# A change to a kernel

A Trainium2 kernel in Tile for eight cores. Each change is traced through the code before it is run; then its result is given, and at the end why.

## The inputs

From the reference program:

~~~python
kernel_name = 'mk_recurrent_d2_jaxref_r8_5a699d'
~~~

The reference program's inputs, by name, type and shape, before any split over the cores:

~~~text
L0_attn_x: bfloat16 [1, 1024, 256]
L0_attn_wq: bfloat16 [256, 256]
L0_attn_wk: bfloat16 [256, 64]
L0_attn_wv: bfloat16 [256, 64]
L0_attn_wo: bfloat16 [256, 256]
L0_ffn_gate: bfloat16 [256, 32]
L0_ffn_gate_up_proj: bfloat16 [32, 256, 192]
L0_ffn_down_proj: bfloat16 [32, 96, 256]
L1_attn_W_qkv: bfloat16 [256, 8192]
L1_attn_W_z: bfloat16 [256, 4096]
L1_attn_W_b: bfloat16 [256, 32]
L1_attn_W_a: bfloat16 [256, 32]
L1_attn_conv_w: bfloat16 [8192, 4]
L1_attn_dt_bias: bfloat16 [32]
L1_attn_A_log: bfloat16 [32]
L1_attn_norm_w: bfloat16 [128]
L1_attn_W_out: bfloat16 [4096, 256]
L1_ffn_Wr: bfloat16 [256, 8]
L1_ffn_Wg: bfloat16 [8, 256, 176]
L1_ffn_Wu: bfloat16 [8, 256, 176]
L1_ffn_Wd: bfloat16 [8, 176, 256]
~~~

## The kernel

This version passes the check below. Parts that the changes do not touch are left out, as marked.

~~~python
import itertools
import numpy as np
import ml_dtypes
import concourse.bass as bass
import concourse.tile as tile
from concourse import mybir
from concourse.kernels.custom_comms.mesh import tile_mesh_allgather_device, tile_mesh_alltoall_device
F32, BF, F16 = mybir.dt.float32, mybir.dt.bfloat16, mybir.dt.float16
ACTF = mybir.ActivationFunctionType
ALU = mybir.AluOpType
AX = mybir.AxisListType
GROUPS = [list(range(8))]
SH = ("core_a", "core_b", "hbm")
_DBG = False
NYA = 6
NPREP = 6
WIN = 8
STAG = 2
RIGHT = "right"
import contextlib
MS = contextlib.nullcontext
def input_shard_spec():
    return {
        "L1_attn_W_z": (None, SH),
        "L1_attn_W_b": (None, SH),
        "L1_attn_W_a": (None, SH),
        "L1_attn_dt_bias": (SH,),
        "L1_attn_A_log": (SH,),
        "L1_attn_W_out": (SH, None),
    }
# ... lines 31 to 71 left out
def kernel(tc, ins, outs):
# ... lines 73 to 77 left out
    def dump(name, ap):
        if _DBG:
            d = nc.dram_tensor("dbg_" + name, list(ap.shape), ap.dtype)
            nc.sync.dma_start(out=d.ap() if hasattr(d, "ap") and callable(d.ap) else d[:], in_=ap)
    with tc.sbuf_pool(name="per", bufs=1) as per:
        P = lambda shape, dt, name: per.tile(shape, dt, name=name)
# ... lines 84 to 114 left out
        PW = lambda shape, dt, name: W2.tile(shape, dt, name=name)
        def prefetch():
            W = {}
            def ld(name, shape, dt=BF):
                W[name] = (P if name in ("mlow", "nmup", "m1", "lvm") else PW)(shape, dt, name)
                return W[name]
# ... lines 121 to 158 left out
        def derived(W):
            g = nc.gpsimd
            hpf = W["hpf"] = P([128, 2, 4], F32, "hpf")
            g.tensor_copy(out=hpf[:, 0, :], in_=W["hp"][:, 0, :])
            nc.scalar.activation(out=hpf[:, 1, :], in_=W["hp"][:, 1, :], func=ACTF.Exp)
            W["onesf"] = P([128, 128], F32, "onesf")
            g.memset(W["onesf"][:], 1.0)
# ... lines 166 to 181 left out
        XN = PW([128, 2, 1024], F16, "XN")
# ... lines 183 to 185 left out
        with tc.sbuf_pool(name="l0", bufs=1) as l0:
            L = lambda shape, dt, name: l0.tile(shape, dt, name=name)
# ... lines 188 to 196 left out
            W = prefetch()
# ... lines 198 to 217 left out
            KT = L([128, 2, 1024], F16, "KT")
            QT = L([128, 2, 4, 4, 32], F16, "QT")
# ... lines 220 to 227 left out
            pc = psB.tile([128, 416], F32, name="pc", tag="p2", bufs=2)
# ... lines 229 to 233 left out
            for k in range(2):
                pt = psB.tile([128, 8, 128], BF, name="pt", tag="pg", bufs=2)
# ... lines 236 to 239 left out
            pt = psB.tile([128, 2, 128], BF, name="pt2", tag="pg", bufs=2)
# ... lines 241 to 243 left out
            pq = psB.tile([128, 288], F32, name="pq", tag="p2", bufs=2)
# ... lines 245 to 247 left out
            for b2 in range(2):
                pk = psB.tile([128, 4, 128], F32, name="pk", tag="p2", bufs=2)
# ... lines 250 to 271 left out
            for g in range(2):
                pt = psB.tile([128, 4, 128], F16, name="pt3", tag="pg", bufs=2)
# ... lines 274 to 276 left out
                pt = psB.tile([128, 8, 128], F16, name="pt4", tag="pg", bufs=2)
# ... lines 278 to 289 left out
            nc.vector.tensor_scalar(out=nm0[:], in0=t8[:, 0:1], scalar1=-1.0, scalar2=None, op0=ALU.mult)
            nc.scalar.activation(out=ex[:], in_=lg[:], func=ACTF.Exp, bias=nm0[:, 0:1])
            nc.vector.scalar_tensor_tensor(out=rw[:], in0=lg[:], scalar=t8[:, 3:4], in1=ex[:], op0=ALU.is_ge, op1=ALU.mult, accum_out=rs[:])
            nc.vector.reciprocal(out=ri[:], in_=rs[:])
# ... lines 294 to 308 left out
            with tc.sbuf_pool(name="att", bufs=3) as att, tc.sbuf_pool(name="moe", bufs=3) as mo:
                pt = psB.tile([128, 2, 128], F16, name="ptx", tag="misc")
# ... lines 311 to 313 left out
                bank = lambda shape, name, tag: psB.tile(shape, F32, name=name, tag=tag, bufs=1 if tag == "misc" else 2)
# ... lines 315 to 338 left out
                def max_rows(g):
# ... lines 340 to 344 left out
                    pm = psB.tile([16, 128], F16, name="pm", tag="misc")
# ... lines 346 to 348 left out
                    pn = psB.tile([128, 4, 128], F32, name="pn", tag="misc")
# ... lines 350 to 355 left out
                def pass2(g, tags):
                    po = psB.tile([128, 4, 128], F32, name="po", tag="acc")
                    pend = None
                    n = 0
                    def pv(kv2, offs, pT):
                        for j, oo in offs:
                            for kk in range(2):
                                kv = kv2 * 2 + kk
                                nq = 16 * (8 - j)
                                nc.tensor.matmul(po[32 * kv:32 * kv + 32, :, 16 * j:128], vA[:, j, g * 4 + kv, :],
                                                 pT[kk][:, oo:oo + 4 * nq].rearrange("p (r q) -> p r q", r=4),
                                                 start=(j == 0), stop=(j == 4))
                    for grp in ((0,), (1, 7), (2, 6), (3, 5), (4,)):
                        for kv2 in range(2):
                            ps = [bank([128, 512], "s2", tags[(n + i_) % len(tags)]) for i_ in range(2)]
                            n += 2
                            pT = [att.tile([128, 512], F16, name="pT", bufs=6) for _ in range(2)]
# ... lines 373 to 384 left out
                            for kk in range(2):
                                for j, oo in offs:
                                    nq = 16 * (8 - j)
                                    ov = ps[kk][:, oo:oo + 4 * nq].rearrange("p (r q) -> p r q", r=4)
                                    nc.tensor.matmul(ov[:, :, 0:16], eyeb[:], mask2[:].unsqueeze(1).to_broadcast([128, 4, 16]), start=False, stop=(j == grp[-1]))
                                nc.scalar.activation(out=pT[kk][:, 0:o], in_=ps[kk][:, 0:o], func=ACTF.Exp)
                            if pend:
                                pv(*pend)
# ... lines 393 to 397 left out
                def out_rows(g):
                    py = psB.tile([128, 4, 4, 32], F32, name="py", tag="misc")
                    for r in range(4):
                        nc.tensor.transpose(py[:, r, :, :].rearrange("p a b -> p (a b)"), oT[:, g, r, :], eyef[:])
                    nc.vector.reciprocal(out=li[:, g, :, :], in_=py[:, :, :, 8])
                    nc.vector.tensor_tensor(out=y[:, g * 4:(g + 1) * 4, :, :].rearrange("p kv r d -> p r kv d"), in0=py[:, :, :, 0:8],
                                            in1=li[:, g, :, :].unsqueeze(3).to_broadcast([128, 4, 4, 8]), op=ALU.mult)
                gS = L([128, 32, 96], F32, "gS")
                uS = L([128, 32, 96], F32, "uS")
                def gate_up():
                    for e2 in range(16):
                        e = 2 * e2
                        pg = bank([128, 2, 192], "pg", "pg")
                        for k in range(2):
                            nc.tensor.matmul(pg[:].rearrange("p a b -> p (a b)"), xnT[:, k, :], gu[:, k, e:e + 2, :].rearrange("p a b -> p (a b)"), start=(k == 0), stop=(k == 1))
                        nc.scalar.copy(out=gS[:, e:e + 2, :], in_=pg[:, :, 0:96])
                        nc.scalar.copy(out=uS[:, e:e + 2, :], in_=pg[:, :, 96:192])
                        yield
                def silu_gate():
                    for i in range(2):
                        es = slice(16 * i, 16 * i + 16)
                        nc.scalar.activation(out=gS[:, es, :], in_=gS[:, es, :], func=ACTF.Silu)
                    for i in range(4):
                        es = slice(8 * i, 8 * i + 8)
                        nc.gpsimd.tensor_tensor(out=gS[:, es, :], in0=gS[:, es, :], in1=rw[:, es].unsqueeze(2).to_broadcast([128, 8, 96]), op=ALU.mult)
                        nc.gpsimd.tensor_tensor(out=hh[:, es, :], in0=gS[:, es, :], in1=uS[:, es, :], op=ALU.mult)
                def down():
                    hv = hh[:].rearrange("p e f -> p (e f)")
                    for k8 in range(6):
                        pt = psB.tile([128, 4, 128], F16, name="pth", tag="pg", bufs=2)
# ... lines 428 to 433 left out
                    for k in range(24):
                        nc.tensor.matmul(pd[:], hT[:, k, :], dn[:, k, :], start=(k == 0), stop=(k == 23))
                        if k % 8 == 7:
                            yield
                    nc.scalar.activation(out=gs[:], in_=pd[:], func=ACTF.Silu)
                    yield
                def run(*gens):
                    gens = list(gens)
                    while gens:
                        for g_ in list(gens):
                            try:
                                next(g_)
                            except StopIteration:
                                gens.remove(g_)
                def warm(tag, n):
                    wt = psB.tile([128, 512], F32, name="wt", tag=tag, bufs=1 if tag == "acc" else 2)
                    for _ in range(n):
                        nc.tensor.matmul(wt[:], eyeb[:], xT[:, 0, 0:512], start=True, stop=True)
                def chain2(g_):
                    for _ in g_:
                        yield next(g_, None)
# ... lines 455 to 487 left out
                pt = psB.tile([128, 2, 128], F16, name="pty", tag="misc")
# ... lines 489 to 491 left out
                psS = psB.tile([128, 256], F32, name="psS", tag="misc")
# ... lines 493 to 500 left out
                    dump("mx", mx[:])
                    dump("s0", sL[:])
                nc.vector.tensor_tensor(out=gs[:], in0=psS[:], in1=gs[:], op=ALU.mult)
                nc.vector.tensor_tensor(out=x1[:], in0=gs[:], in1=xo[:], op=ALU.add)
                dump("x1", x1[:])
                s6 = L([128, 6], F32, "s6")
                m2 = L([128, 2], F32, "m2")
                nc.vector.bn_stats(out=s6[:], in_=x1[:])
                nc.vector.bn_aggr(out=m2[:], in_=s6[:])
                ve = L([128, 1], F32, "ve")
                r1 = L([128, 1], F32, "r1")
                nc.vector.tensor_scalar(out=ve[:], in0=m2[:, 1:2], scalar1=1e-5, scalar2=None, op0=ALU.add)
                nc.gpsimd.tensor_tensor(out=r1[:], in0=ve[:], in1=phalf[:, 0:1], op=ALU.pow)
                xn1 = L([128, 256], F32, "xn1")
                xh = L([128, 256], F16, "xh")
                xl = L([128, 256], F16, "xl")
                nc.vector.tensor_scalar(out=xn1[:], in0=x1[:], scalar1=m2[:, 0:1], scalar2=r1[:, 0:1], op0=ALU.subtract, op1=ALU.mult)
                nc.vector.tensor_copy(out=xh[:], in_=xn1[:])
                nc.vector.tensor_tensor(out=xl[:], in0=xn1[:], in1=xh[:], op=ALU.subtract)
                xlT = L([128, 2, 128], F16, "xlT")
                pt = psB.tile([128, 4, 128], F16, name="ptn", tag="misc")
                for k in range(2):
                    nc.tensor.transpose(pt[:, k, :], xh[:, k * 128:(k + 1) * 128], eyeh[:])
                    nc.tensor.transpose(pt[:, 2 + k, :], xl[:, k * 128:(k + 1) * 128], eyeh[:])
                nc.vector.tensor_copy(out=xn1T[:], in_=pt[:, 0:2, :])
                nc.scalar.copy(out=xlT[:], in_=pt[:, 2:4, :])
                wr = W["wr"]
                pr = psB.tile([128, 8], F32, name="pr", tag="pg", bufs=2)
                for k in range(2):
                    nc.tensor.matmul(pr[:], xn1T[:, k, :], wr[:, k, :], start=(k == 0), stop=False)
                for k in range(2):
                    nc.tensor.matmul(pr[:], xlT[:, k, :], wr[:, k, :], start=False, stop=(k == 1))
                lg1 = L([128, 8], F32, "lg1")
                u8 = L([128, 8], F32, "u8")
                ex1 = L([128, 8], F32, "ex1")
                rs1 = L([128, 1], F32, "rs1")
                nc.vector.tensor_copy(out=lg1[:], in_=pr[:])
                nc.vector.max(out=u8[:], in_=lg1[:])
                nc.vector.tensor_scalar(out=rs1[:], in0=u8[:, 0:1], scalar1=-1.0, scalar2=None, op0=ALU.mult)
                nc.scalar.activation(out=ex1[:], in_=lg1[:], func=ACTF.Exp, bias=rs1[:, 0:1])
                rs2 = L([128, 1], F32, "rs2")
                nc.vector.scalar_tensor_tensor(out=rw1[:], in0=lg1[:], scalar=u8[:, 1:2], in1=ex1[:], op0=ALU.is_ge, op1=ALU.mult, accum_out=rs2[:])
                nc.vector.reciprocal(out=rs2[:], in_=rs2[:])
                nc.vector.tensor_scalar(out=rw1[:], in0=rw1[:], scalar1=rs2[:, 0:1], scalar2=None, op0=ALU.mult)
            pscm.__exit__(None, None, None)
        l1cm = tc.sbuf_pool(name="l1", bufs=1)
        l1 = l1cm.__enter__()
        P = lambda shape, dt, name: l1.tile(shape, dt, name=name)
        qkvT = P([128, 8, 1024], BF, "qkvT")
        zsT = P([128, 4, 1024], BF, "zsT")
        sqq = P([128, 2, 1024], BF, "sqq")
        eo = P([128, 5, 8, 4], F32, "eo")
        kb = P([128, 2, 8, 4], BF, "kb")
        YA = P([128, NYA, 256], BF, "YA")
        YZ = P([128, 8 - NYA, 256], BF, "YZ")
        epsq = P([128, 1], F32, "epsq")
        nc.vector.memset(epsq[:], 1.28e-10)
        W["Yb"] = [[P([128, 4, 128], BF, f"Yb{i}_{l}") for l in range(6)] if i != 2 else None for i in range(NPREP)]
        Yb2 = P([128, 6, 4, 128], BF, "Yb2")
        W["Yb"][2] = [Yb2[:, l] for l in range(6)]
        c2cm = tc.sbuf_pool(name="cvp", bufs=1)
        c2 = c2cm.__enter__()
        P = lambda shape, dt, name: c2.tile(shape, dt, name=name)
        V, A_, G = nc.vector, nc.scalar, nc.gpsimd
        mm = nc.tensor.matmul
        tile_mesh_allgather_device(tc, X1[:].rearrange("p r k t -> p r (k t)"), xn1T[:].rearrange("p k t -> p (k t)"), "R p f -> S p R f", replica_groups=GROUPS)
        ab = P([128, 8, 8], F32, "ab")
        hpf = W["hpf"]
        w1 = P([128, 8, 8], F32, "w1")
        w2 = P([128, 8, 8], F32, "w2")
        w3 = P([128, 8, 8], F32, "w3")
        gt = P([128, 4, 8], F32, "gt")
        gcl = P([128, 4, 8], F32, "gcl")
        ea = P([128, 5, 8, 4], F32, "ea")
        gc = P([128, 4, 8], F32, "gc")
        lss = P([128, 8, 2], F32, "lss")
        gT3 = P([96, 2, 128], BF, "gT3")
        gcT = P([32, 2, 128], F32, "gcT")
        gr1 = P([32, 2, 128], F32, "gr1")
        g1b = P([32, 2, 128], BF, "g1b")
        g2b = P([32, 2, 128], BF, "g2b")
        gbounce = [nc.dram_tensor(f"gbounce{i}", [96, 128], BF) for i in range(2)]
        fl = lambda a: a[:].rearrange("p a b -> p (a b)")
        hc = lambda a: a[:].rearrange("p c h -> p h c")
        eps6 = P([128, 1], F32, "eps6")
        V.memset(eps6[:], 1e-6)
        for k, eng in enumerate((V, V)):
            xnc = eng.tensor_copy(out=XN[:, k, :].rearrange("p (b c q) -> p b c q", b=8, c=8), in_=X1[:, :, k, :].rearrange("p c (b q) -> p b c q", b=8))
        with tc.psum_pool(name="psD", bufs=2) as psD, tc.sbuf_pool(name="cv", bufs=2) as cv:
            h1 = P([128, 8, 176], F16, "h1")
            h1T = P([128, 11, 128], F16, "h1T")
            for e2 in range(4):
                pgg = psD.tile([128, 2, 176], F32, name="pgg", tag="m1")
                puu = psD.tile([128, 2, 176], F32, name="puu", tag="m2", bufs=3)
                for ptile, w in ((pgg, W["wg"]), (puu, W["wu"])):
                    for k in range(2):
                        mm(ptile[:].rearrange("p a b -> p (a b)"), xn1T[:, k, :], w[:, k, 2 * e2:2 * e2 + 2, :].rearrange("p a b -> p (a b)"), start=(k == 0), stop=(k == 1))
                sg = cv.tile([128, 2, 176], F32, name="sg1")
                A_.activation(out=sg[:], in_=pgg[:], func=ACTF.Silu)
                sw = cv.tile([128, 2, 176], F32, name="sw1")
                swi = G.tensor_tensor(out=sw[:], in0=sg[:], in1=rw1[:, 2 * e2:2 * e2 + 2].unsqueeze(2).to_broadcast([128, 2, 176]), op=ALU.mult)
                with tc.issue_after((xnc if e2 >= 2 else swi).ins):
                    V.tensor_tensor(out=h1[:, 2 * e2:2 * e2 + 2, :], in0=sw[:], in1=puu[:], op=ALU.mult)
            pa = psD.tile([128, 8, 8], F32, name="pa", tag="m1")
            for ch in range(8):
                for k in range(2):
                    mm(pa[:, ch, :], XN[:, k, ch * 128:(ch + 1) * 128], W["wab"][:, k, :], start=(k == 0), stop=(k == 1))
            V.tensor_copy(out=ab[:], in_=pa[:])
            def splits(i, pT_):
                V.tensor_copy(out=gcT[:, i], in_=pT_)
                V.tensor_copy(out=g1b[:, i], in_=gcT[:, i])
                V.tensor_tensor(out=gr1[:, i], in0=gcT[:, i], in1=g1b[:, i], op=ALU.subtract)
                V.tensor_copy(out=g2b[:, i], in_=gr1[:, i])
                V.tensor_copy(out=gT3[0:32, i, :], in_=g1b[:, i])
                V.tensor_copy(out=gT3[32:64, i, :], in_=g2b[:, i])
                V.tensor_tensor(out=gT3[64:96, i, :], in0=gr1[:, i], in1=g2b[:, i], op=ALU.subtract)
                nc.sync.dma_start(out=gbounce[i][:, :], in_=gT3[:, i])
                nc.sync.dma_start(out=W["LD" if i else "L24"][12:24, :, :], in_=gbounce[i][:, :].rearrange("(q c) t -> q c t", c=8))
            def gates():
                V.tensor_tensor(out=w1[:, 0:4], in0=ab[:, :, 0:4].rearrange("p c h -> p h c"), in1=hpf[:, 0, :].unsqueeze(2).to_broadcast([128, 4, 8]), op=ALU.add)
                V.tensor_scalar(out=w1[:, 4:8], in0=ab[:, :, 4:8].rearrange("p c h -> p h c"), scalar1=-1.0, scalar2=None, op0=ALU.mult)
                V.tensor_scalar(out=w2[:], in0=w1[:], scalar1=-1.0, scalar2=None, op0=ALU.mult)
                V.tensor_tensor(out=w2[:], in0=w2[:], in1=w1[:], op=ALU.min)
                A_.activation(out=w2[:], in_=w2[:], func=ACTF.Exp)
                A_.activation(out=w3[:], in_=w2[:], func=ACTF.Ln, bias=1.0)
                yield
                gu_ = cv.tile([128, 8, 8], F32, name="gu_")
                V.tensor_scalar(out=gu_[:], in0=w2[:], scalar1=-0.5, scalar2=1.0, op0=ALU.mult, op1=ALU.add)
                V.tensor_tensor(out=gu_[:], in0=gu_[:], in1=w2[:], op=ALU.mult)
                V.tensor_tensor(out=w3[:], in0=w3[:], in1=gu_[:], op=ALU.max)
                V.scalar_tensor_tensor(out=w3[:], in0=w1[:], scalar=0.0, in1=w3[:], op0=ALU.max, op1=ALU.add)
                yield
                V.tensor_tensor(out=gt[:], in0=w3[:, 0:4], in1=hpf[:, 1, :].unsqueeze(2).to_broadcast([128, 4, 8]), op=ALU.mult)
                V.tensor_scalar(out=gt[:], in0=gt[:], scalar1=-1.0, scalar2=-100.0, op0=ALU.mult, op1=ALU.max)
                yield
                pgt = psD.tile([128, 192], F32, name="pg", tag="m3", bufs=1)
                pg = pgt[:, 0:64].rearrange("p (a b) -> p a b", a=2)
                mm(pg[:, 0, :], W["utri"][:], fl(gt), start=True, stop=True)
                mm(pg[:, 1, :], W["onesf"][:], fl(gt), start=True, stop=True)
                pT_ = pgt[0:32, 64:192]
                mm(pT_, fl(gt), W["utri"][:], start=True, stop=True)
                yield
                splits(0, pT_)
                gb = gbounce[0][:, :].rearrange("(k h c) t -> k h c t", k=3, h=4)
                for h in range(4):
                    nc.sync.dma_start(out=W["R24"][h:12:4, :, h, :], in_=gb[:, h, :, :])
                yield
                V.tensor_copy(out=fl(gc), in_=pg[:, 0, :])
                V.tensor_copy(out=ea[:, 0].rearrange("p c h -> p h c"), in_=pg[:, 1, :].rearrange("p (h c) -> p h c", h=4))
                V.tensor_tensor(out=ea[:, 1], in0=ea[:, 0], in1=gc[:].rearrange("p h c -> p c h"), op=ALU.subtract)
                yield
            def late():
                nc.scalar.preload_act_table_set("natural_log_exp_and_others")
                A_.activation(out=lss[:], in_=pss[:], func=ACTF.Ln, bias=eps6[:, 0:1])
                lk = lss[:, :, :].unsqueeze(3).to_broadcast([128, 8, 2, 2])
                kr2 = lambda ap: ap.rearrange("p c (k r) -> p c k r", k=2)
                spb = w3[:, 4:8].rearrange("p h c -> p c h")
                lk4 = cv.tile([128, 8, 4], F32, name="lk4")
                lnr = cv.tile([128, 8, 4], F32, name="lnr")
                V.tensor_copy(out=kr2(lk4[:]), in_=lk)
                V.scalar_tensor_tensor(out=lnr[:], in0=lk4[:], scalar=-1.0, in1=spb, op0=ALU.mult, op1=ALU.subtract)
                V.tensor_tensor(out=gcl[:], in0=lnr[:].rearrange("p c h -> p h c"), in1=gc[:], op=ALU.add)
                V.tensor_copy(out=ea[:, 2].rearrange("p c h -> p h c"), in_=gcl[:])
                V.scalar_tensor_tensor(out=ea[:, 3], in0=lk4[:], scalar=-0.5, in1=spb, op0=ALU.mult, op1=ALU.subtract)
                yield
                pT_ = psD.tile([32, 128], F32, name="pT2_", tag="m3", bufs=1)
                nc.tensor.transpose(pT_[:], fl(gcl), eyef[:])
                splits(1, pT_[:])
                yield
            pss = psD.tile([128, 8, 2], F32, name="pss", tag="m5", bufs=1)
            def conv():
                mxs = {}
                def project(t, n):
                    if n == 0:
                        mxs[t] = cv.tile([128, 1032], BF, name="mixed")
                        G.memset(mxs[t][:, 0:8], 0.0)
                    pp = psD.tile([128, 512], F32, name="pp", tag="m1")
                    for k in range(2):
                        mm(pp[:], W["wqkv"][:, k, t * 128:(t + 1) * 128], XN[:, k, 512 * n:512 * n + 512], start=(k == 0), stop=(k == 1))
                    V.tensor_copy(out=mxs[t][:, 8 + 512 * n:520 + 512 * n], in_=pp[:])
                for n in range(2):
                    project(0, n)
                    yield
                for t in range(8):
                    for n in range(2):
                        if t < 7:
                            project(t + 1, n)
                            yield
                        mx_ = mxs[t]
                        pv = psD.tile([128, 512], F32, name="pv", tag="m2", bufs=3)
                        for i in range(4):
                            mm(pv[:], W["dg"][:, t, i, :], mx_[:, 5 + i + 512 * n:517 + i + 512 * n], start=(i == 0), stop=(i == 3))
                        A_.activation(out=qkvT[:, t, 512 * n:512 * n + 512], in_=pv[:], func=ACTF.Silu)
                        yield
                    if 3 <= t <= 4:
                        for ch in range(8):
                            mm(pss[:, ch, t - 3:t - 2], sq[:, ch * 128:(ch + 1) * 128], onesb[:, 0:1], start=True, stop=True)
                    if t == 4:
                        yield "ss"
                    if t < 2:
                        V.scalar_tensor_tensor(out=sqq[:, t, :], in0=qkvT[:, t, :], scalar=128 * 1.28e-4, in1=qkvT[:, t, :], op0=ALU.mult, op1=ALU.mult)
                    elif t < 4:
                        sq = cv.tile([128, 1024], BF, name="sq")
                        V.tensor_tensor(out=sq[:], in0=qkvT[:, t, :], in1=qkvT[:, t, :], op=ALU.mult)
                        yield
            def zt():
                for h in range(4):
                    for n in range(2):
                        pz = psD.tile([128, 512], F32, name="pz", tag="m4", bufs=1)
                        for k in range(2):
                            mm(pz[:], W["wz"][:, k, h * 128:(h + 1) * 128], XN[:, k, 512 * n:512 * n + 512], start=(k == 0), stop=(k == 1))
                        A_.activation(out=zsT[:, h, 512 * n:512 * n + 512], in_=pz[:], func=ACTF.Silu)
                        yield
            def moe_down():
                h1v = h1[:].rearrange("p e f -> p (e f)")
                for k4 in range(3):
                    with tc.issue_after(xnc.ins):
                        n = min(4, 11 - 4 * k4)
                        pt = psD.tile([128, 4, 128], F16, name="pt5", tag="m4", bufs=1)
                        for k in range(n):
                            kk = k4 * 4 + k
                            nc.tensor.transpose(pt[:, k, :], h1v[:, kk * 128:(kk + 1) * 128], eyeh[:])
                        V.tensor_copy(out=h1T[:, 4 * k4:4 * k4 + n, :], in_=pt[:, 0:n, :])
                    yield
                with tc.issue_after(xnc.ins):
                    pd = psD.tile([128, 256], F32, name="pd1", tag="m4", bufs=1)
                    for k in range(11):
                        mm(pd[:], h1T[:, k, :], W["wd"][:, k, :], start=(k == 0), stop=(k == 10))
                    A_.activation(out=G1[:], in_=pd[:], func=ACTF.Silu)
                dump("g1", G1[:])
                yield
            mscm = tc.manual_schedule(engines={mybir.EngineType.Activation})
            mscm.__enter__()
            tc.keep_in_program_order(nc.scalar.preload_act_table_set("natural_log_exp_and_others"))
            gg = gates()
            next(gg)
            cc = conv()
            for i, _ in enumerate(gg):
                next(cc)
            zz = itertools.chain(moe_down(), zt())
            n = 0
            ll = late()
            for x in cc:
                n += 1
                if n % 2 == 0:
                    next(zz, None)
                if x == "ss":
                    next(ll)
                    next(cc)
                    next(ll)
            for _ in zz:
                pass
            with tc.issue_after(swi.ins):
                for i in range(NPREP):
                    for l in range(6):
                        nc.gpsimd.tensor_copy(out=W["Yb"][i][l][:], in_=eyeb[:].unsqueeze(1).to_broadcast([128, 4, 128]))
            mscm.__exit__(None, None, None)
        pre = tc.keep_in_program_order(nc.scalar.preload_act_table_set("natural_log_exp_and_others"))
        iacm = tc.issue_after(pre.ins)
        iacm.__enter__()
        A_.activation(out=eo[:, 0:4], in_=ea[:, 0:4], func=ACTF.Exp)
        V.tensor_scalar(out=kb[:, 0], in0=eo[:, 2], scalar1=-1.0, scalar2=None, op0=ALU.mult)
        V.tensor_copy(out=kb[:, 1], in_=eo[:, 1])
        c2cm.__exit__(None, None, None)
        W2cm.__exit__(None, None, None)
        egl, kds, vsc, ksc = eo[:, 0], kb[:, 1], eo[:, 3], kb[:, 0]
        dump("qkvT", qkvT[:])
        dump("zs", zsT[:])
        with tc.psum_pool(name="psF", bufs=8) as psF, tc.sbuf_pool(name="ck", bufs=4) as ck:
            def g_(shape, dt, name):
                return psF.tile(shape, dt, name=name, tag="g")
            def a_(shape, dt, name):
                return psF.tile(shape, dt, name=name, tag="a")
            NB = dict(D=2, KK=4, A=2, M=NPREP, Kt=2, DT=3, eg=2, Ks=5, so=2, oz=2, lf=2, ff=2, og=2, Sd=2, Vn=3, Sb=3)
            def c_(shape, dt, name):
                return ck.tile(shape, dt, name=name, bufs=NB.get(name, WIN))
            bc4 = lambda ap: ap.unsqueeze(1).to_broadcast([128, 4, 128])
            sc4 = lambda t, ch: t[:, ch, :].unsqueeze(2).to_broadcast([128, 4, 128])
            prepd = {}
            scand = {}
            S0 = c_([128, 4, 128], BF, "Sb")
            V.memset(S0[:], 0.0)
            scand[-1] = S0
            kr = lambda ap: ap.rearrange("p (k r) t -> p k r t", k=2)
            cells = {}
            def t_(ch, name, shape=(128, 4, 128), dt=BF):
                cells[(ch, name)] = t = c_(list(shape), dt, name)
                return t
            def b_(shape, dt, name):
                return psF.tile(shape, dt, name=name, tag="b")
            f4 = lambda t: t[:].rearrange("p a b -> p (a b)")
            k2 = lambda ap: ap.unsqueeze(2).to_broadcast([128, 2, 2, 128])
            def ops_of(ch):
                tk = slice(ch * 128, ch * 128 + 128)
                L24, R24, LD = W["L24"], W["R24"], W["LD"]
                rr = lambda: R24[:, ch].rearrange("p h t -> p (h t)")
                C = lambda n: cells[(ch, n)]
                ps = {}
                prep, side, scan, post = [], [], [], []
                def op(lst, eng, dur, alloc=(), free=(), need=()):
                    def deco(fn):
                        lst.append((eng, dur, alloc, free, need, fn))
                        return fn
                    return deco
                @op(prep, "PE", .53, alloc=("b",))
                def _():
                    p = ps["e1"] = b_([128, 4, 128], F32, "pe")
                    mm(f4(p), LD[:, ch, :], rr(), start=True, stop=False)
                    mm(p[:], eyeb[:], bc4(W["mlow"][:]), start=False, stop=True)
                @op(prep, "ACT", .48, alloc=("D",), free=("b",))
                def _():
                    A_.activation(out=t_(ch, "D")[:], in_=ps["e1"][:], func=ACTF.Exp, scale=-1.0)
                @op(prep, "PE", .27, alloc=("b",))
                def _():
                    p = ps["kk"] = b_([128, 4, 128], F32, "pkk")
                    for kh in range(2):
                        mm(p[:, kh, :], qkvT[:, 2 + kh, tk], qkvT[:, 2 + kh, tk], start=True, stop=True)
                        mm(p[:, 2 + kh, :], qkvT[:, 2 + kh, tk], qkvT[:, kh, tk], start=True, stop=True)
                @op(prep, "DVE", .6, alloc=("KK",), free=("b",))
                def _():
                    V.tensor_copy(out=t_(ch, "KK")[:], in_=ps["kk"][:])
                @op(prep, "DVE", .335, alloc=("A",), free=("D",))
                def _():
                    V.tensor_tensor(out=kr(t_(ch, "A")[:]), in0=k2(C("KK")[:, 0:2, :]), in1=kr(C("D")[:]), op=ALU.mult)
                @op(prep, "POOL", 1.1, alloc=("M",), free=("A",))
                def _():
                    G.tensor_tensor(out=t_(ch, "M")[:], in0=C("A")[:], in1=bc4(eyeb[:]), op=ALU.add)
                T = lambda: C("XT")[:, 0:512].rearrange("p (h t) -> p h t", h=4)
                X = lambda: C("XT")[:, 512:1024].rearrange("p (h t) -> p h t", h=4)
                @op(prep, "DVE", .335)
                def _():
                    t_(ch, "XT", (128, 1152))
                    V.tensor_tensor(out=T(), in0=C("M")[:], in1=bc4(W["m1"][:]), op=ALU.mult)
                @op(prep, "PE", .27, alloc=("b",))
                def _():
                    p = ps["x0"] = b_([128, 4, 128], BF, "px")
                    for h in range(4):
                        nc.tensor.transpose(p[:, h, :], T()[:, h, :], eyeb[:])
                @op(prep, "ACT", .48, free=("b",))
                def _():
                    A_.copy(out=X(), in_=ps["x0"][:])
                def level(l, s):
                    nb = 64 // s
                    half = lambda ap, w: ap.rearrange("p (n w s) -> p n w s", w=2, s=s)[:, :, w, :]
                    halfs = lambda ap, w: ap.rearrange("p h (n w s) -> p h n w s", w=2, s=s)[:, :, :, w, :]
                    Yt = W["Yb"][ch % NPREP][l]
                    lvm = W["lvm"]
                    @op(prep, "PE", .14, alloc=("b",))
                    def _():
                        p = ps["y"] = b_([128, 4, 64], F32, "py")
                        for h in range(4):
                            mm(p[:, h, :], C("M")[:, h, :], half(X()[:, h, :], 1), start=True, stop=True)
                    @op(prep, "DVE", .335, free=("b",))
                    def _():
                        p = ps["y"]
                        V.tensor_tensor(out=halfs(Yt[:], 1) if nb > 1 else Yt[:, :, 64:128],
                                        in0=p[:].rearrange("p h (n s) -> p h n s", s=s) if nb > 1 else p[:],
                                        in1=(lvm[:, l, :].rearrange("p (n s) -> p n s", s=s).unsqueeze(1).to_broadcast([128, 4, nb, s]) if nb > 1
                                             else lvm[:, l, :].unsqueeze(1).to_broadcast([128, 4, 64])), op=ALU.mult)
                    @op(prep, "PE", .27 if s < 64 else .14, alloc=("b",))
                    def _():
                        p = ps["xt"] = b_([128, 2, 4, 64], F32, "px2")
                        if s < 64:
                            for h in range(4):
                                mm(p[:, 0, h, :], Yt[:, h, :], half(T()[:, h, :], 0), start=True, stop=True)
                        for h in range(4):
                            mm(p[:, 1, h, :], T()[:, h, :], half(Yt[:, h, :], 1), start=True, stop=True)
                    @op(prep, "ACT", .48 if s < 64 else .27, free=("b",) if s < 64 else ("b", "M"))
                    def _():
                        p = ps["xt"]
                        if s < 64:
                            ov = C("XT")[:, 0:2 * (512 + s)].rearrange("p (w r) -> p w r", w=2)[:, :, 0:512].rearrange("p w (n two s) -> p w n two s", two=2, s=s)[:, :, :, 0, :]
                            A_.copy(out=ov, in_=p[:].rearrange("p w h (n s) -> p w (h n) s", s=s))
                        else:
                            A_.copy(out=X()[:, :, 64:128], in_=p[:, 1])
                for l, s in enumerate((2, 4, 8, 16, 32, 64)):
                    level(l, s)
                @op(prep, "PE", .27, alloc=("b",), free=("Ks",), need=(("side", ch, 4),))
                def _():
                    p = ps["w"] = b_([128, 4, 128], F32, "pw")
                    for h in range(4):
                        mm(p[:, h, :], C("Ks")[:, h, :], X()[:, h, :], start=True, stop=True)
                @op(prep, "ACT", .48, free=("b",))
                def _():
                    A_.copy(out=t_(ch, "WT")[:], in_=ps["w"][:])
                @op(side, "PE", .4, alloc=("b",))
                def _():
                    p = ps["k"] = b_([128, 6, 128], BF, "pk")
                    for t in range(6):
                        nc.tensor.transpose(p[:, t, :], qkvT[:, 2 + t, tk], eyeb[:])
                @op(side, "DVE", .2, alloc=("Kt",))
                def _():
                    V.tensor_copy(out=t_(ch, "Kt", (128, 2, 128))[:], in_=ps["k"][:, 0:2, :])
                @op(side, "DVE", .6, free=("b",))
                def _():
                    V.tensor_tensor(out=t_(ch, "Vs")[:], in0=ps["k"][:, 2:6, :], in1=sc4(vsc, ch), op=ALU.mult)
                @op(side, "POOL", 1.1, alloc=("Ks",))
                def _():
                    G.tensor_tensor(out=kr(t_(ch, "Ks")[:]), in0=k2(C("Kt")[:]), in1=kr(sc4(ksc, ch)), op=ALU.mult)
                @op(side, "POOL", 1.1, free=("Kt",))
                def _():
                    G.tensor_tensor(out=kr(t_(ch, "Kd")[:]), in0=k2(C("Kt")[:]), in1=kr(sc4(kds, ch)), op=ALU.mult)
                @op(side, "PE", .53, alloc=("b",))
                def _():
                    p = ps["e2"] = b_([128, 4, 128], F32, "pe2")
                    mm(f4(p), L24[:, ch, :], rr(), start=True, stop=False)
                    mm(p[:], eyeb[:], bc4(W["nmup"][:]), start=False, stop=True)
                @op(side, "ACT", .48, alloc=("DT",), free=("b",))
                def _():
                    A_.activation(out=t_(ch, "DT")[:], in_=ps["e2"][:], func=ACTF.Exp)
                @op(side, "DVE", .335, free=("DT", "KK"), need=(("prep", ch, 4), ("prep", ch, 5)))
                def _():
                    V.tensor_tensor(out=kr(t_(ch, "PT")[:]), in0=k2(C("KK")[:, 2:4, :]), in1=kr(C("DT")[:]), op=ALU.mult)
                @op(side, "PE", .27, alloc=("b",))
                def _():
                    p = ps["e3"] = b_([128, 4, 128], F32, "pe3")
                    mm(f4(p), W["L12"][:], rr(), start=True, stop=True)
                @op(side, "ACT", .48, alloc=("eg",), free=("b",))
                def _():
                    A_.activation(out=t_(ch, "eg")[:], in_=ps["e3"][:], func=ACTF.Exp)
                @op(side, "POOL", 1.1, free=("eg",))
                def _():
                    G.tensor_tensor(out=kr(t_(ch, "Qg")[:]), in0=kr(C("eg")[:]), in1=k2(qkvT[:, 0:2, tk]), op=ALU.mult)
                Sb = lambda: cells[(ch - 1, "Sb")]
                if ch < 7:
                    @op(scan, "POOL", 1.0, alloc=("Sd",))
                    def _():
                        G.tensor_tensor(out=t_(ch, "Sd", dt=F32)[:], in0=Sb()[:], in1=sc4(egl, ch), op=ALU.mult)
                @op(scan, "PE", .53, alloc=("b",), need=(("prep", ch, -1), ("side", ch, -1)))
                def _():
                    p = ps["v"] = b_([128, 4, 128], F32, "pv")
                    for h in range(4):
                        mm(p[:, h, :], X()[:, h, :], C("Vs")[:, h, :], start=True, stop=False)
                        mm(p[:, h, :], C("WT")[:, h, :], Sb()[:, h, :], start=False, stop=True)
                @op(scan, "DVE", .6, alloc=("Vn",), free=("b",))
                def _():
                    V.tensor_copy(out=t_(ch, "Vn")[:], in_=ps["v"][:])
                if ch < 7:
                    @op(scan, "PE", .27, alloc=("b",))
                    def _():
                        p = ps["s"] = b_([128, 4, 128], F32, "psn")
                        for h in range(4):
                            mm(p[:, h, :], C("Kd")[:, h, :], C("Vn")[:, h, :], start=True, stop=True)
                    @op(scan, "DVE", .6, alloc=("Sb",), free=("b", "Sd"))
                    def _():
                        V.tensor_tensor(out=t_(ch, "Sb")[:], in0=ps["s"][:], in1=C("Sd")[:], op=ALU.add)
                @op(post, "PE", .53, alloc=("b",), free=("Vn", "Sb"), need=(("scan", ch, 3 if ch < 7 else 2),))
                def _():
                    p = ps["o"] = b_([128, 4, 128], F32, "po")
                    for h in range(4):
                        mm(p[:, h, :], Sb()[:, h, :], C("Qg")[:, h, :], start=True, stop=False)
                        mm(p[:, h, :], C("Vn")[:, h, :], C("PT")[:, h, :], start=False, stop=True)
                @op(post, "ACT", .48, alloc=("so",))
                def _():
                    A_.activation(out=t_(ch, "so")[:], in_=ps["o"][:], func=ACTF.Square)
                @op(post, "DVE", .6, alloc=("oz",), free=("b",))
                def _():
                    V.tensor_tensor(out=t_(ch, "oz")[:], in0=ps["o"][:], in1=zsT[:, :, tk], op=ALU.mult)
                @op(post, "PE", .53, alloc=("b",), free=("so",))
                def _():
                    p = ps["f"] = b_([128, 4, 128], F32, "pf")
                    mm(p[:], onesb[:], C("so")[:], start=True, stop=False)
                    mm(kr(p[:]), onesb[:], sqq[:, :, tk].unsqueeze(2).to_broadcast([128, 2, 2, 128]), start=False, stop=True)
                @op(post, "ACT", .57, alloc=("lf",), free=("b",))
                def _():
                    A_.activation(out=t_(ch, "lf", dt=F32)[:], in_=ps["f"][:], func=ACTF.Ln, scale=1.0 / 128, bias=epsq[:, 0:1])
                @op(post, "ACT", .52, alloc=("ff",), free=("lf",))
                def _():
                    A_.activation(out=t_(ch, "ff")[:], in_=C("lf")[:], func=ACTF.Exp, scale=-0.5)
                @op(post, "DVE", .335, alloc=("og",), free=("oz", "ff"))
                def _():
                    V.tensor_tensor(out=t_(ch, "og")[:], in0=C("oz")[:], in1=C("ff")[:], op=ALU.mult)
                @op(post, "PE", .53, alloc=("b",), free=("og",))
                def _():
                    p = ps["y2"] = b_([128, 256], F32, "py2")
                    for h in range(4):
                        mm(p[:], C("og")[:, h, :], W["woutn"][:, h, :], start=(h == 0), stop=(h == 3))
                @op(post, "ACT", .27, free=("b",))
                def _():
                    A_.copy(out=YA[:, ch, :] if ch < NYA else YZ[:, ch - NYA, :], in_=ps["y2"][:])
                return {"prep": prep, "side": side, "scan": scan, "post": post}
            cells[(-1, "Sb")] = S0
# ... lines 983 to 1038 left out
            NBS = dict(NB)
            NBS["b"] = 8
            WTS = {'prep': -0.05, 'side': 0, 'scan': -0.3, 'post': 0.32, 'ch': 0.02, ('side', 6): 0.14, ('scan', 2): 0.36, ('prep', 4): -0.2, ('post', 4): 0.02, ('post', 2): -0.04, ('scan', 5): 0.13, ('post', 3): 0.05, ('scan', 6): 0.07, ('scan', 7): 0.16, ('post', 5): -0.06, ('scan', 1): 0.23, ('side', 2): -0.34, ('post', 6): -0.34, ('scan', 4): 0.4, ('post', 1): -0.06, ('post', 0): -0.3, ('prep', 5): -0.01, ('post', 7): -0.43, ('side', 0): 0.01, ('side', 3): -0.07, ('scan', 3): 0.31, ('side', 1): 0.0, ('side', 5): 0.08, ('scan', 0): 0.27, ('prep', 6): 0.0, ('prep', 7): -0.0, ('side', 4): 0.03, ('prep', 3): 0.0, ('prep', 0): -0.0, ('side', 7): 0.02}
# ... lines 1042 to 1048 left out
        P = lambda shape, dt, name: fin.tile(shape, dt, name=name)
        YR = Yb2[:, 0:4].rearrange("p l h t -> p (l h t)").rearrange("p (r n) -> p r n", r=8)
# ... lines 1051 to 1056 left out
        with tc.psum_pool(name="psG", bufs=1) as psG:
            warm = psG.tile([128, 512], F32, name="warm")
            for _ in range(5):
                nc.tensor.matmul(warm[:], onesb[:], YA[:, 0:2, :].rearrange("p a n -> p (a n)"), start=True, stop=True)
            pf = psG.tile([128, 256], F32, name="pf")
# ... lines 1062 to 1066 left out
        XA = P([128, 8, 256], BF, "XA")
# ... lines 1068 to 1074 left out
~~~

## The check

Each version is built for the chip and then run in the instruction-level simulator with its race detector on. The run must end, and the outputs must be finite and agree with the reference within bounds. A version can fail by a data race, a semaphore race, a deadlock, NaN or inf, wrong values, a read of memory that it has not written, or a refusal by the build. The simulator fills memory that was never written with NaN and refuses most reads of bytes that still belong to an earlier tile. Tile gives a tile its slot at its first write; tiles of one tag take their slots in the order in which the code first writes them, while other ready work may be reordered; a deadlock over slots is found when the kernel is built. The race detector takes semaphore waits and drains, with what follows from them, as order. Queue order serves between TensorE's matmuls and transposes, except in the row-tile case below; on another engine it does not order a compute instruction's write after an earlier compute instruction's read, whatever the distance. It also counts as data races, when nothing orders them, two engines on one PSUM bank and 32-partition quadrant, reads included; two matmuls from different row tiles of one tiling mode into one bank and quadrant; and two Pool instructions in which different Q7 cores both read or both write the same 16 partitions, the cores being counted from each operand's start partition. A wait on an engine's compute instruction covers its earlier compute instructions. Most reads of SBUF or PSUM bytes last written under another tensor's name are refused, padding included.

## Change 1, to the kernel above

~~~diff
--- before.py
+++ after.py
@@ -698,7 +698,7 @@
                     if t == 4:
                         yield "ss"
                     if t < 2:
-                        V.scalar_tensor_tensor(out=sqq[:, t, :], in0=qkvT[:, t, :], scalar=128 * 1.28e-4, in1=qkvT[:, t, :], op0=ALU.mult, op1=ALU.mult)
+                        G.scalar_tensor_tensor(out=sqq[:, t, :], in0=qkvT[:, t, :], scalar=128 * 1.28e-4, in1=qkvT[:, t, :], op0=ALU.mult, op1=ALU.mult)
                     elif t < 4:
                         sq = cv.tile([128, 1024], BF, name="sq")
                         V.tensor_tensor(out=sq[:], in0=qkvT[:, t, :], in1=qkvT[:, t, :], op=ALU.mult)
~~~

### Trace

1. One hunk, one line in `conv()`. For `t < 2`, the `scalar_tensor_tensor` that fills `sqq[:, t, :]` moves from `V` (VectorE) to `G` (GpSimd). It reads `qkvT[:, t, :]` twice and writes BF [128, 1024]. The immediate is 128 * 1.28e-4 = 0.016384, with op0 and op1 both mult. No tag, shape, index, PSUM bank or explicit semaphore changes.

2. Memory legality: does any operand sit in PSUM, which GpSimd cannot touch? `qkvT = P([128, 8, 1024], BF, "qkvT")` and `sqq = P([128, 2, 1024], BF, "sqq")` are both taken from `l1`, opened by `tc.sbuf_pool(name="l1", bufs=1)`. At t=0 the operands are rows of 1024 bf16 starting at byte 0. At t=1 they start at byte 2048. Both starts are multiples of 2 and lie on partition 0, so the operands are SBUF and aligned.

3. Instruction legality: may GpSimd run the two-op form with an immediate between two tensors? The kernel's other printed Pool instructions are `tensor_tensor`, `tensor_copy` and `memset`. The Trainium skill's GPSIMD page describes Pool elementwise work as microcode loops over up to two input streams, and computes the ordinary path in fp32. This form has two streams, one immediate and no accumulator, so it asks for no third stream. The skill does not say by name whether `scalar_tensor_tensor` is accepted on Pool. This is the one open point for a build refusal; nothing printed shows a refusal.

4. Producer order. `A_.activation(out=qkvT[:, t, 512 * n:512 * n + 512], in_=pv[:], func=ACTF.Silu)` runs for n=0 and n=1 before the branch on `t` is traced. At t=0 both halves, columns 0:512 and 512:1024, are written in the code before the Pool read. At t=1 the same holds for row 1. Tile records the read after write across ACT and Pool and emits the wait, so each read finds written bytes of the same tensor.

5. Consumer order. The printed reader is in `post`: `mm(kr(p[:]), onesb[:], sqq[:, :, tk]...)`. It is traced after all of `conv()`; `tk` for ch=0 is 0:128, for ch=4 it is 512:640, and for ch=7 it is 896:1024. Each needs both rows, t=0 and t=1. The dependency is now PE on Pool instead of PE on DVE, and Tile derives it from the accesses. Later `qkvT` accesses in `ops_of` are reads, so there is no later overwrite of rows 0 or 1 to order against the Pool read.

6. Does Pool queue order close a cycle? Around t=0 the printed sequence is `project(1, 0)` with `G.memset(mxs[1][:, 0:8])`, conv of t=0, `project(1, 1)`, conv again, then the Pool product for row 0. Next comes `project(2, 0)`, whose memset needs the slot of `mixed` 0 (cv has bufs=2), freed by the four-tap matmuls of t=0. Those matmuls need only `project(0, n)` and `dg`. The product for row 0 waits on ACT, which waits on these same matmuls. Neither matmuls nor Silu wait on a later Pool instruction. At t=1 the product stands likewise before the memset of `mixed` 3, whose slot frees with the matmuls of t=1. For t=2 and beyond there is no product. The `Yb` copies after `swi` write other tiles, so every wait points back to earlier work.

7. ACT is under `manual_schedule`, hence its order is held. Could a held ACT instruction before the row's Silu need the Pool product? Silu of t=0 and t=1 needs `pv`; the `moe_down` and `zt` activations need `h1T` and `XN`. None reads `sqq`. The chain is open-ended.

8. Pool neighbours. The product covers partitions 0-127, as do the `mixed` memsets and `Yb` copies, so core k keeps partitions 16k to 16k+15 in each. No two different cores meet one partition, which settles the core clash. Contention with VectorE over the shared ports only blocks in time.

9. Values. The product is q*q*0.016384, computed in fp32 and rounded to bf16, in the same operation order as before. The result feeds a sum inside Ln with `epsq`, so no new non-finite value is introduced.

10. `list_schedule` is left out; it orders later chunk work, and its inputs in `ops_of` are untouched. The riskiest new access is Pool's read of `qkvT[:, t, :]`, closed by the two Silu writes traced just before it and Tile's cross-engine wait. The remaining doubt is acceptance of the instruction on Pool. The forecast is a pass, with a build refusal as the main alternative.

Verdict before the run: it passes the check (chance of passing: 66 in 100).

### Result

The version was refused by the build.

~~~text
ValueError: I-1402: Engine Pool is invalid for TensorScalarPtr instruction. Must be DVE. A scalar_tensor_tensor runs only on the Vector engine (DVE), and the compiler refuses the program. Use nc.vector.scalar_tensor_tensor
~~~

## Trying a fix

Step 3 left this point open. Message I-1402 settles it: Pool is invalid for `TensorScalarPtr`, the form of the changed `G.scalar_tensor_tensor` that fills `sqq`. The repair stays on Pool with two `tensor_tensor` multiplies, a form printed there already, and a broadcast constant. No other printed Pool line has the slip.

~~~diff
--- before.py
+++ after.py
@@ -585,4 +585,6 @@
         eps6 = P([128, 1], F32, "eps6")
         V.memset(eps6[:], 1e-6)
+        qsc = P([128, 1], BF, "qsc")
+        V.memset(qsc[:], 128 * 1.28e-4)
         for k, eng in enumerate((V, V)):
             xnc = eng.tensor_copy(out=XN[:, k, :].rearrange("p (b c q) -> p b c q", b=8, c=8), in_=X1[:, :, k, :].rearrange("p c (b q) -> p b c q", b=8))
@@ -699,5 +701,6 @@
                         yield "ss"
                     if t < 2:
-                        G.scalar_tensor_tensor(out=sqq[:, t, :], in0=qkvT[:, t, :], scalar=128 * 1.28e-4, in1=qkvT[:, t, :], op0=ALU.mult, op1=ALU.mult)
+                        G.tensor_tensor(out=sqq[:, t, :], in0=qkvT[:, t, :], in1=qsc[:, 0:1].to_broadcast([128, 1024]), op=ALU.mult)
+                        G.tensor_tensor(out=sqq[:, t, :], in0=sqq[:, t, :], in1=qkvT[:, t, :], op=ALU.mult)
                     elif t < 4:
                         sq = cv.tile([128, 1024], BF, name="sq")
~~~

Both instructions are Pool `tensor_tensor` with BF operands in SBUF, so the refused form is gone. Tile orders the second multiply after the first. New risks are one small tile in `cvp`, the broadcast of a `[128, 1]` view, and values: 0.016384 becomes about 0.016357 in BF, and one more rounding is added. The product only adds a small term beside the squares of `so`, so the bounds should hold. Chance of passing: 88 in 100.

The patched version passed the check.

The run confirms that the build accepts two Pool `tensor_tensor` multiplies and that the outputs stay within bounds; the patched version was not run on a chip. The patch cures the fault for the check and keeps the work on Pool. It gives up the single instruction, its unrounded intermediate and the exact factor. "the squares of `so`" is inexact: `so` already holds the squares. That the term is "small" was not measured.

## Why change 1 failed

The rule comes from the build's message: a `scalar_tensor_tensor` runs only on the Vector engine, and `G` is `nc.gpsimd`. Operands, memory and order play no part. In the first kernel the same call stood on `V`, the engine that the message requires, and that alone protected it.

On a chip. The build refuses this version, so no program exists and nothing reaches a chip.

The trace in hindsight. Step 3 asked the right question, left it open and leaned the wrong way. It argued that an operation with two streams, an immediate and no accumulator asks for no third stream; capability of the cores is not acceptance of the opcode. It then took comfort from "nothing printed shows a refusal".

The printed code gave a hint: the Pool arithmetic calls shown are `tensor_tensor`, while each printed `scalar_tensor_tensor` is on `nc.vector` or `V`, as in `gates()` and `late()`. That pattern is a warning, not proof; the rule itself is first stated by the message. The patched version passed with the form that the pattern showed on Pool.

Step 10 did name a build refusal as the main alternative. The steps on order answered questions on which the refusal does not turn. In step 6, "need only `project(0, n)` and `dg`" is too narrow: each `pv` also needs a slot of tag `m2`, freed by the reader of an earlier `puu` or `pv`. Step 9's factor, 0.016384, is right.

To carry over. When a change moves an instruction to another engine, check that the opcode itself is accepted there before tracing order; `scalar_tensor_tensor` is accepted on the Vector engine only, by the build's message.
